# A change to a kernel

A Trainium2 kernel in raw Bass. Each change is traced through the code before it is run; then its result is given, and at the end why.

## The inputs

From the reference program:

~~~python
kernel_name = 'mk_seq_postln_d1_jaxref_r8_55fa6e'
~~~

The reference program's inputs, by name, type and shape:

~~~text
L0_attn_h_t: float32 [1, 2048, 128]
L0_attn_W_DQ: float32 [128, 32]
L0_attn_b_DQ: float32 [32]
L0_attn_W_UQ: float32 [32, 1024]
L0_attn_b_UQ: float32 [1024]
L0_attn_W_DKV: float32 [128, 32]
L0_attn_b_DKV: float32 [32]
L0_attn_W_UK: float32 [32, 1024]
L0_attn_b_UK: float32 [1024]
L0_attn_W_UV: float32 [32, 1024]
L0_attn_b_UV: float32 [1024]
L0_attn_W_QR: float32 [32, 256]
L0_attn_b_QR: float32 [256]
L0_attn_W_KR: float32 [128, 32]
L0_attn_b_KR: float32 [32]
L0_attn_W_O: float32 [1024, 128]
L0_attn_b_O: float32 [128]
L0_ffn_w_gate: int32 [384, 128]
L0_ffn_w_up: int32 [384, 128]
L0_ffn_w_down: int32 [128, 384]
~~~

## The kernel

This version passes the check below. Parts that the changes do not touch are left out, as marked.

~~~python
import numpy as np
import concourse.bass as bass
from concourse import mybir
from contextlib import ExitStack
F32 = mybir.dt.float32
F32R = mybir.dt.float32r
I32 = mybir.dt.int32
BF16 = mybir.dt.bfloat16
ALU = mybir.AluOpType
ACT = mybir.ActivationFunctionType
AX = mybir.AxisListType
def attention_ffn(nc, x, xT, latw, qw, wqr4, vw, bo, ffw, out, HEADS):
    P = 128
    S = x.shape[0]
    D = x.shape[1]
    R = wqr4.shape[2]
    FEAT = 2 * R
    QB = 512
    NJ = S // QB
    NB = HEADS * NJ
    QT = QB // P
    KT = S // P
    STEPS = KT // 2
    HALF = S // 2
# ... lines 25 to 31 stand in the diff
    OC = D + 2
    H = ffw.shape[1] // 3
    HT = H // P
    SCALE = 1.0 / float(np.sqrt(P + R))
    WSCALE = float(np.float32(1.0 / 127.0))
    EPS = 1e-5
    assert UNITS == STEPS and D == P and x.shape[1] == P
    ctx = ExitStack()
    with ctx:
        def sb(name, shape, dt=F32):
            return ctx.enter_context(nc.sbuf_tensor(name, shape, dt))
        def ps(name, shape):
            return ctx.enter_context(nc.psum_tensor(name, shape, F32))
        def sem(name):
            return ctx.enter_context(nc.semaphore(name))
        xT_sb = sb("xT_sb", [P, S])
        resid = sb("resid", [P, KT, D])
        bo_sb = sb("bo_sb", [P, D])
# ... lines 50 to 58 left out
        wlat_sb, blat_sb = views(latw_sb, (2, 4 * R),
                                 (2,))
        qw_sb = sb("qw_sb", list(qw.shape))
        uq4_sb, ukb_sb, buq_sb, qbias = views(
            qw_sb, (HEADS, 4 * R),
            (HEADS, R + 1),
            (HEADS,),
            (HEADS,))
        vw_sb = sb("vw_sb", list(vw.shape))
        uv2_sb, wo_sb = views(vw_sb, (HEADS, CR),
# ... lines 69 to 76 stand in the diff
        mhalf = sb("mhalf", [P, KT])
        k_hi2 = sb("k_hi2", [P, S], F32R)
        k_lo2 = sb("k_lo2", [P, S], F32R)
        k_lo1 = sb("k_lo1", [FEAT + 2, S], F32R)
        cq_hl = sb("cq_hl", [P, S], F32R)
        vals = sb("vals", [P, KT, P], F32R)
        vals_b = sb("vals_b", [P, KT, FEAT], BF16)
        wqf = sb("wqf", [P, HEADS, FEAT])
        wq = sb("wq", [P, HEADS, FEAT], F32R)
        wq_now = sb("wq_now", [P, 2 * FEAT], F32R)
        qb_now = sb("qb_now", [P, 1])
        uwf = sb("uwf", [P, HEADS])
        uw = sb("uw", [P, HEADS], F32R)
        uconst = sb("uconst", [P, HEADS])
        u = sb("u", [P, HEADS * KT])
        ub = sb("ub", [P, HEADS])
        wvof = sb("wvof", [CR, HEADS, OC])
        wvo_hi = sb("wvo_hi", [CR, HEADS, OC], F32R)
        wvo_lo = sb("wvo_lo", [CR, HEADS, OC], F32R)
        q_hl = [sb(f"q_hl{j}", [P, QB], F32R) for j in range(NJ)]
        q_hm = [sb(f"q_hm{j}", [FEAT + 2, QB], F32R) for j in range(NJ)]
        mx_part = [sb(f"mx_part{j}", [P, QT, 4]) for j in range(2)]
        mx = sb("mx", [P, QT])
        mxu = sb("mxu", [P, QT])
        shift = sb("shift", [P, QT])
        shift_hl = sb("shift_hl", [P, QT, 2], F32R)
        NPH = 4
        p_hi = [sb(f"p_hi{n}", [P, 2 * QB], F32R) for n in range(NPH)]
# ... lines 105 to 112 stand in the diff
        ctx_ps = ps("ctx_ps", [P, QB])
        misc = ps("misc", [P, QB])
        outp = misc[:, :].rearrange("p (t c) -> p t c", t=2)
        stats = sb("stats", [P, KT, 6])
# ... lines 117 to 121 left out
        h_f = sb("h_f", [P, HT, QB])
        hidden_hi = (k_hi2, k_lo2)
        h_hi = [t[:, 0:HT * QB].rearrange("p (k q) -> p k q", k=HT) for t in hidden_hi]
        h_lo_sb = sb("h_lo_sb", [P, 2, HT, QB], F32R)
        h_lo = [h_lo_sb[:, n] for n in range(2)]
        sil = sb("sil", [P, HT, QB])
        in_k = sem("in_k")
        in_t = [sem(f"in_t{c}") for c in range(NJ)]
        in_q = sem("in_q")
        in_r = sem("in_r")
        in_v = sem("in_v")
        in_x = sem("in_x")
# ... lines 134 to 139 stand in the diff
        dve_k = sem("dve_k")
        lo1_ok = sem("lo1_ok")
        pe_c = sem("pe_c")
        act_c = sem("act_c")
        dve_c = sem("dve_c")
        pe_w = sem("pe_w")
        act_w = sem("act_w")
        dve_w = sem("dve_w")
        u_ok = sem("u_ok")
        wvo_ok = sem("wvo_ok")
        wq_ok = sem("wq_ok")
# ... lines 151 to 154 left out
        unit_max = sem("unit_max")
# ... lines 156 to 160 left out
        phi_ok = sem("phi_ok")
        pf_ok = sem("pf_ok")
        plo_dve = sem("plo_dve")
        plo_pool = sem("plo_pool")
# ... lines 165 to 170 stand in the diff
        added = sem("added")
        ffw_ok = sem("ffw_ok")
        ln = sem("ln")
        pool_ln = sem("pool_ln")
        x1T_ps = sem("x1T_ps")
        x1T_ok = sem("x1T_ok")
        x1lo_ok = sem("x1lo_ok")
        gate_ok = sem("gate_ok")
        up_ok = sem("up_ok")
        sil_ok = sem("sil_ok")
# ... lines 181 to 187 stand in the diff
        resid_v = x.rearrange("(t p) d -> p t d", p=P)
        out_v = out.rearrange("(t p) d -> p t d", p=P)
        def chunk(c):
            return slice(c * QB, (c + 1) * QB)
        def blocks(eng, body):
            body(0, 0)
            with eng.Fori(0, HEADS - 1) as t:
                for c in range(1, NJ + 1):
                    body(t, c)
            for c in range(NB - NJ + 1, NB):
                body(HEADS - 1, c - NB + NJ)
        def is_block(t, c):
            return not isinstance(t, int) or 0 <= NJ * t + c < NB
        def is_first(t, c):
            return isinstance(t, int) and NJ * t + c == 0
        def is_last(t):
            return isinstance(t, int) and t == HEADS - 1
        def nth(t, c):
            return t * NJ + c
# ... lines 207 to 210 left out
        def wait_lo(eng, t, c, s):
            c, s = c + s // STEPS, s % STEPS
            pool = len([k for k in POOL_STEPS if k <= s])
            n = len(POOL_STEPS)
            if s in POOL_STEPS:
                eng.wait_ge(plo_pool, t * (NJ * n) + (c * n + pool))
# ... lines 217 to 221 left out
        def first_use(t, c):
            return c == 1 and not isinstance(t, int)
        def step_index(t, c, s):
            return NJ * STEPS * t + c * STEPS + s if isinstance(t, int) else STEPS * NJ
        def head_of(t, c):
            return t + c // NJ
        def gate_t(k):
# ... lines 229 to 239 stand in the diff
        CONST_ALL = 12
        LN_VAR = 2 * QT
        LN_ALL = LN_VAR + QT
        @block.sync
        def _(sp):
            sp.dma_start(latw_sb[:, :], latw).then_inc(in_k, 16)
            for c in range(NJ):
                sp.dma_start(xT_sb[:, chunk(c)], xT[:, chunk(c)]).then_inc(in_t[c], 16)
                if c == 1:
                    sp.dma_start(qw_sb[:, :], qw).then_inc(in_q, 16)
                    sp.dma_start(wqf[:, :, R:FEAT], wqr4).then_inc(in_r, 16)
            sp.dma_start(resid[:, :, :], resid_v).then_inc(in_x, 16)
# ... lines 252 to 254 left out
            for j in range(NJ):
                sp.wait_ge(ln, (NJ + j + 1) * LN_ALL)
                sp.dma_start(out_v[:, j * QT:(j + 1) * QT, :], resid[:, j * QT:(j + 1) * QT, :]).then_inc(out_ok, 16)
            sp.wait_ge(out_ok, 16 * NJ)
        @block.gpsimd
        def _(pool):
            nc.gpsimd.memset(ones[:, :], 1.0).then_inc(const, 1)
            nc.gpsimd.memset(ident[:, :], 0.0).then_inc(const, 1)
            nc.gpsimd.memset(mhalf[:, :], -0.5).then_inc(const, 1)
            nc.gpsimd.memset(vals[:, :, SUM:LO].bitcast(F32), 0.0).then_inc(const, 1)
            nc.gpsimd.memset(vals[:, :, SUM2:P].bitcast(F32), 0.0).then_inc(const, 1)
            nc.gpsimd.memset(vals_b[:, :, SUM:FEAT], 0.0).then_inc(const, 1)
            nc.gpsimd.memset(wvof[:, :, D:OC], 0.0).then_inc(const, 1)
            pool.wait_ge(const, 7)
            nc.gpsimd.memset(vals[:, :, SUM:SUM + 1].bitcast(F32), 1.0).then_inc(const, 1)
            nc.gpsimd.memset(vals_b[:, :, SUM:SUM + 1], 1.0).then_inc(const, 1)
            pool.wait_ge(const, 9)
            nc.gpsimd.memset(wvof[SUM:SUM + 1, :, DEN:DEN + 1], 1.0).then_inc(const, 1)
            pool.wait_ge(const, 10)
            nc.gpsimd.memset(wvof[SUM2:CR, :, DEN:DEN + 1], 1.0).then_inc(const, 1)
            pool.wait_ge(const, 11)
            nc.gpsimd.affine_select(out=ident[:, :], in_=ident[:, :], compare_op=ALU.not_equal, fill=1.0,
                                    base=0, pattern=[[-1, P]], channel_multiplier=1).then_inc(const, 1)
# ... lines 278 to 280 left out
            nc.gpsimd.tensor_copy(twice(wq_now), wq[:, 0:1, :].to_broadcast([P, 2, FEAT])).then_inc(wq_ok, 1)
            pool.wait_ge(act_w, 5)
            pool.wait_ge(in_q, 16)
            nc.gpsimd.tensor_copy(qb_now[:, :], qbias[:, 0:1]).then_inc(wq_ok, 1)
            pool.wait_ge(in_x, 32)
            nc.gpsimd.tensor_tensor(resid[:, :, :], resid[:, :, :],
                                    bo_sb[:, :].unsqueeze(1).to_broadcast([P, KT, D]), ALU.add).then_inc(pool_r, 1)
# ... lines 288 to 290 left out
            nc.gpsimd.tensor_copy(wf_hi[:, :], wffn[:, :]).then_inc(ffw_ok, 1)
            pool.wait_ge(ffw_ok, 2)
            nc.gpsimd.tensor_tensor(wf_lo[:, :], wffn[:, :], wf_hi[:, :], ALU.subtract).then_inc(ffw_ok, 1)
            def rsqrt(n):
                cols = slice((n % NJ) * QT, (n % NJ + 1) * QT)
                pool.wait_ge(ln, n * LN_ALL + LN_VAR)
# ... lines 297 to 304 stand in the diff
                            wait_used(pool, t, c, s)
                        nc.gpsimd.tensor_tensor(p_lo[s % NPH][:, :], p_f[s % NPF][:, :], p_hi[s % NPH][:, :],
                                                ALU.subtract).then_inc(plo_pool, 1)
                    if s == STEPS - 2 and is_first(t, c):
                        pool.wait_ge(act_w, ACT_W_ALL)
                        nc.gpsimd.tensor_copy(wvo_hi[:, :, :], wvof[:, :, :]).then_inc(wvo_ok, 1)
                        pool.wait_ge(wvo_ok, 1)
                        nc.gpsimd.tensor_tensor(wvo_lo[:, :, :], wvof[:, :, :], wvo_hi[:, :, :],
                                                ALU.subtract).then_inc(wvo_ok, 1)
                    if s == STEPS - 2 and c == 1 and not isinstance(t, int):
                        pool.wait_ge(qlo_ok, t * NJ + NJ)
                        nc.gpsimd.tensor_copy(twice(wq_now),
                                              wq[:, bass.ds(t + 1, 1), :].to_broadcast([P, 2, FEAT])).then_inc(wq_ok, 1)
                        nc.gpsimd.tensor_copy(qb_now[:, :], qbias[:, bass.ds(t + 1, 1)]).then_inc(wq_ok, 1)
# ... lines 319 to 337 stand in the diff
                src = score[c // 2][:, (c % 2) * QB:(c % 2 + 1) * QB]
                nc.scalar.activation(k_hi2[:, chunk(c)], src, ACT.Identity, bias=blat_sb[:, 1:2]).then_inc(act_k, 1)
            def latent_queries(c):
                act.wait_ge(pe_c, c + 1)
                src = mscore[:, (c % 2) * QB:(c % 2 + 1) * QB]
                nc.scalar.activation(cq_hl[:, chunk(c)], src, ACT.Identity, bias=blat_sb[:, 0:1]).then_inc(act_c, 1)
            for c in range(NJ):
                if c < 2:
                    latent_queries(c)
                if c == 2:
                    act.wait_ge(pe_w, 1)
                    wqp = misc[:, 0:HEADS * (R + 1)].rearrange("p (h c) -> p h c", h=HEADS)
                    nc.scalar.copy(wqf[:, :, 0:R], wqp[:, :, 0:R]).then_inc(act_w, 1)
                    nc.scalar.copy(uwf[:, :], wqp[:, :, R]).then_inc(act_w, 1)
                    act.wait_ge(pe_w, 2)
                    act.wait_ge(in_q, 16)
                    for r in range(2):
                        nc.scalar.copy(qbias[FEAT * r:FEAT * r + R, :], ctx_ps[0:R, 0:HEADS]).then_inc(act_w, 1)
                    nc.scalar.copy(uconst[:, :], ctx_ps[:, HEADS:2 * HEADS]).then_inc(act_w, 1)
                keys(c)
            def queries(t, c):
                j = c % NJ
                act.wait_ge(proj_ok, nth(t, c) + 1)
                nc.scalar.activation(q_hl[j][:, :], misc[:, :], ACT.Identity, bias=qb_now[:, 0:1]).then_inc(qhi_ok, 1)
                nc.scalar.activation(q_hm[j][0:FEAT, :], misc[0:FEAT, :], ACT.Identity, bias=qb_now[0:FEAT, 0:1]).then_inc(qhi_ok, 1)
            def shift_row(t, c):
                act.wait_ge(row_ok, nth(t, c) + 1)
# ... lines 365 to 374 stand in the diff
                act.wait_ge(pe_w, 3 + n)
                vp = ctx_ps[:, :].rearrange("p (t c) -> p t c", t=KT // 2)
                kt = slice(n * KT // 2, (n + 1) * KT // 2)
                nc.scalar.copy(vals[:, kt, HI:HI + R], vp[:, :, 0:R]).then_inc(act_w, 1)
                nc.scalar.copy(vals[:, kt, LO:LO + R], vp[:, :, R:2 * R]).then_inc(act_w, 1)
                nc.scalar.copy(vals_b[:, kt, 0:R], vp[:, :, 0:R]).then_inc(act_w, 1)
            act.wait_ge(dve_k, NJ)
            for c in range(NJ):
                nc.scalar.copy(k_lo1[0:FEAT, chunk(c)], k_lo2[0:FEAT, chunk(c)]).then_inc(lo1_ok, 1)
            shift_row(0, 0)
            def output_weights(n):
                act.wait_ge(pe_w, 6 + n)
                nc.scalar.copy(wvof[:, n * HH:(n + 1) * HH, 0:D],
                               misc[0:CR, :].rearrange("p (h d) -> p h d", h=HH)).then_inc(act_w, 1)
            def body(t, c):
                for s in range(STEPS):
                    if s == 1 and not (isinstance(t, int) and NJ * t + c == 0):
                        context(t, c - 1)
                    act.wait_ge(score_ok, nstep(t, c, s) + 1)
                    if step_index(t, c, s) >= NPH:
                        act.wait_ge(pvhi_ok, nstep(t, c, s) - (NPH - 1))
# ... lines 396 to 401 stand in the diff
                        output_weights(s - 3)
                    if s == 6 and is_block(t, c + 1):
                        shift_row(t, c + 1)
                    if s == STEPS - 1 and is_last(t):
                        transposed(c - 1)
            def transposed(j):
                act.wait_ge(x1T_ps, j + 1)
# ... lines 409 to 430 stand in the diff
                src = score[c // 2][:, (c % 2) * QB:(c % 2 + 1) * QB]
                nc.vector.scalar_tensor_tensor(out=k_lo2[:, chunk(c)], in0=src, scalar=blat_sb[:, 1:2],
                                               in1=k_hi2[:, chunk(c)], op0=ALU.add, op1=ALU.subtract).then_inc(dve_k, 1)
            def latent_queries(c):
                dve.wait_ge(act_c, c + 1)
                src = mscore[:, (c % 2) * QB:(c % 2 + 1) * QB]
                nc.vector.scalar_tensor_tensor(out=cq_hl[lo, chunk(c)], in0=src[lo, :], scalar=blat_sb[lo, 0:1],
                                               in1=cq_hl[lo, chunk(c)], op0=ALU.add, op1=ALU.subtract).then_inc(dve_c, 1)
            dve.wait_ge(in_k, 16)
            for c in range(NJ):
                if c < 2:
                    latent_queries(c)
                if c == 1:
                    dve.wait_ge(in_q, 16)
                    nc.vector.tensor_tensor(ub[:, :], buq_sb[:, :], ukb_sb[:, :, R], ALU.mult).then_inc(u_ok, 1)
                if c == 2:
                    dve.wait_ge(act_w, 2)
# ... lines 448 to 451 left out
                    for r in (1, 3):
                        part = slice(R * r, R * (r + 1))
                        nc.vector.tensor_tensor(wq[part, :, :], wqf[part, :, :], wq[part, :, :], ALU.subtract).then_inc(dve_w, 1)
                        nc.vector.tensor_tensor(uw[part, :], uwf[part, :], uw[part, :], ALU.subtract).then_inc(dve_w, 1)
                keys(c)
            def queries(t, c):
                j = c % NJ
                dve.wait_ge(qhi_ok, nth(t, c) * 2 + 2)
                nc.vector.scalar_tensor_tensor(out=q_hl[j][lo, :], in0=misc[lo, :], scalar=qb_now[lo, 0:1], in1=q_hl[j][lo, :],
                                               op0=ALU.add, op1=ALU.subtract).then_inc(qlo_ok, 1)
            def unit(t, c, k, src=mscore):
                for i in range(2):
                    col = (k % 2) * 2 + i
                    dve.wait_ge(unit_ok, nhalf(t, c, k, i) + 1)
                    nc.vector.reduce_max(mx_part[(c + k // UNITS) % 2][:, k % UNITS // 2, col:col + 1],
                                         src[:, i * QB:(i + 1) * QB], AX.X).then_inc(unit_max, 1)
            def shifts(t, c):
                j, b = c % NJ, nth(t, c)
                off = head_of(t, c) * KT + j * QT
                uj = u[:, off:off + QT] if isinstance(off, int) else u[:, bass.ds(off, QT)]
                dve.wait_ge(unit_max, nhalf(t, c, UNITS, 0))
                nc.vector.reduce_max(mx[:, :], mx_part[c % 2][:, :, :], AX.X).then_inc(mchain, 1)
                dve.wait_ge(mchain, b * 4 + 1)
                nc.vector.tensor_tensor(mxu[:, :], mx[:, :], uj, ALU.add).then_inc(mchain, 1)
                dve.wait_ge(mchain, b * 4 + 2)
                nc.vector.tensor_tensor(shift[:, :], uj, mxu[:, :], ALU.subtract).then_inc(mchain, 1)
# ... lines 478 to 480 left out
                nc.vector.tensor_tensor(shift_hl[:, :, 1], shift[:, :], shift_hl[:, :, 0], ALU.subtract).then_inc(shift_ok, 1)
            def add_context(t, c, half):
                j, n = c % NJ, nth(t, c) * 2 + half
                dve.wait_ge(outp_ok, n + 1)
                rd = rden[:, 2 * half:2 * half + 2]
                nc.vector.reciprocal(rd, outp[:, :, DEN]).then_inc(den_ok, 1)
                dve.wait_ge(den_ok, n + 1)
                for i in range(2):
                    tile = j * QT + 2 * half + i
# ... lines 490 to 500 stand in the diff
                    dve.wait_ge(pe_w, 5)
                    nc.vector.tensor_tensor(u[:, :].rearrange("p (h t) -> p h t", h=HEADS),
                                            ctx_ps[:, 0:KT * HEADS].rearrange("p (t h) -> p h t", h=HEADS),
                                            uconst[:, :].unsqueeze(2).to_broadcast([P, HEADS, KT]), ALU.add).then_inc(u_ok, 1)
# ... lines 505 to 508 left out
            def body(t, c):
                for s in range(STEPS):
                    if s == 5 and is_block(t, c + 1):
                        shifts(t, c + 1)
                    k = s + AHEAD
                    if is_block(t, c + k // UNITS):
                        unit(t, c, k)
                    if s not in POOL_STEPS:
# ... lines 517 to 519 left out
                        nc.vector.tensor_tensor(p_lo[s % NPH][:, :], p_f[s % NPF][:, :], p_hi[s % NPH][:, :],
                                                ALU.subtract).then_inc(plo_dve, 1)
                    if s == 2 and is_block(t, c + 2):
                        queries(t, c + 2)
                    if s == 0 and not (isinstance(t, int) and NJ * t + c == 0):
                        context(t, c - 1)
                    if s in (3, 4) and not (isinstance(t, int) and NJ * t + c == 0):
                        add_context(t, c - 1, s - 3)
                    if s == STEPS - 1 and is_last(t):
                        transposed(c - 1)
                    if s == 5 and is_last(t):
                        dve.wait_ge(added, nth(t, c) * QT)
                        statistics(c - 1)
                    if s == 6 and is_last(t):
# ... lines 534 to 540 stand in the diff
            def statistics(n):
# ... lines 542 to 547 stand in the diff
            def normalise(n):
                j = n % NJ
                dve.wait_ge(pool_ln, 2 * n + 2)
# ... lines 551 to 588 stand in the diff
            pe.wait_ge(in_k, 16)
            for c in range(NJ):
                if c == 2:
                    pe.wait_ge(in_q, 16)
                    for h in range(HEADS):
                        last = nc.tensor.matmul(misc[:, h * (R + 1):(h + 1) * (R + 1)],
                                                uq4_sb[:, h, :], ukb_sb[:, h, :],
                                                start=True, stop=True)
                    last.then_inc(pe_w, 1)
                    for h in range(HEADS):
                        nc.tensor.matmul(ctx_ps[0:R, h:h + 1], ukb_sb[:, h, 0:R], buq_sb[:, h:h + 1], start=True, stop=True)
                    pe.wait_ge(u_ok, 1)
                    pe.wait_ge(const, CONST_ALL)
                    nc.tensor.matmul(ctx_ps[:, HEADS:2 * HEADS], ones[:, :], ub[:, :], start=True, stop=True).then_inc(pe_w, 1)
                pe.wait_ge(in_t[c], 16)
                if c < 2:
                    latent_queries(c)
                nc.tensor.matmul(score[c // 2][:, (c % 2) * QB:(c % 2 + 1) * QB], wlat_sb[:, 1, :], xT_sb[:, chunk(c)],
                                 start=True, stop=True).then_inc(pe_k, 1)
            pe.wait_ge(dve_c, 2)
            for c in range(2, NJ):
                latent_queries(c)
            def project(t, c):
                if c % NJ == 0:
                    pe.wait_ge(wq_ok, head_of(t, c) * 2 + 2)
# ... lines 614 to 621 left out
            def rows(t, c):
                pe.wait_ge(shift_ok, nth(t, c) + 1)
                for q in range(QT):
                    last = nc.tensor.matmul(misc[0:2, q * P:(q + 1) * P], shift_hl[:, q, :], ident_r[:, :],
                                            start=True, stop=True)
                last.then_inc(row_ok, 1)
            def scores(j, s):
                for a in range(2):
# ... lines 630 to 632 left out
                    last = nc.tensor.matmul(o, k_lo1[:, kt], q_hm[j][:, :], start=False, stop=True)
                last.then_inc(score_ok, 1)
            def contract(t, c, s):
                k = s % STEPS
                pe.wait_ge(phi_ok, nstep(t, c, s) + 1)
                for a in range(2):
                    last = nc.tensor.matmul(ctx_ps[:, :], vals[:, 2 * k + a, :], p_hi[k % NPH][:, a * QB:(a + 1) * QB],
                                            start=(k == 0 and a == 0), stop=False)
                last.then_inc(pvhi_ok, 1)
            def contract_lo(t, c, s):
# ... lines 643 to 645 left out
                for kk in (k - 1, k):
                    for a in range(2):
                        last = nc.tensor.matmul(ctx_ps[FEAT * a:FEAT * (a + 1), :], vals_b[:, 2 * kk + a, :],
                                                p_lo[kk % NPH][:, a * QB:(a + 1) * QB],
                                                start=False, stop=(kk == STEPS - 1))
                last.then_inc(pvlo_ok, 1)
            def project_context(t, c, half):
                hd = head_of(t, c)
                w_hi, w_lo = (w[:, hd, :] if isinstance(hd, int) else
                              w[:, bass.ds(hd, 1), :].rearrange("p a d -> p (a d)") for w in (wvo_hi, wvo_lo))
# ... lines 656 to 664 stand in the diff
                    o = (t % (KT // 2)) * 2 * R
                    nc.tensor.matmul(ctx_ps[:, o:o + R], k_hi2[0:R, t * P:(t + 1) * P], ident_r[0:R, 0:R],
                                     start=True, stop=True)
                    last = nc.tensor.matmul(ctx_ps[:, o + R:o + 2 * R], k_lo2[0:R, t * P:(t + 1) * P], ident_r[0:R, 0:R],
                                            start=True, stop=True)
                last.then_inc(pe_w, 1)
            def output_weights(n):
                for h in range(HH):
                    last = nc.tensor.matmul(misc[0:CR, h * D:(h + 1) * D], uv2_sb[:, n * HH + h, :],
                                            wo_sb[:, n * HH + h, :], start=True, stop=True)
# ... lines 675 to 680 stand in the diff
                if n == UNITS:
                    pe.wait_ge(qlo_ok, 2)
# ... lines 683 to 690 stand in the diff
                    values(0)
                if n == 2:
                    pe.wait_ge(dve_c, 2)
                    project(0, 1)
                if n == 3:
                    pe.wait_ge(act_w, 8)
                    values(1)
                if n == 5:
                    pe.wait_ge(dve_c, NJ)
                    pe.wait_ge(act_w, 11)
                    for t in range(KT):
# ... lines 702 to 711 stand in the diff
                first = isinstance(t, int) and NJ * t + c == 0
                for s in range(STEPS):
                    k = s + AHEAD
                    if s == 2 and is_block(t, c + 2):
                        pe.wait_ge(row_in, nth(t, c) + 1)
                        project(t, c + 2)
                    if s == 6 and is_block(t, c + 1):
                        if first:
                            pe.wait_ge(act_w, ACT_W_ALL)
                        else:
                            pe.wait_ge(added, nth(t, c) * QT)
                        rows(t, c + 1)
                    if is_block(t, c + k // UNITS):
                        if k % UNITS == 0:
                            pe.wait_ge(qlo_ok, nth(t, c + k // UNITS) + 1)
                        for i in range(2):
                            pe.wait_ge(unit_max, nhalf(t, c, k, i) - 1)
                            half_unit((c + k // UNITS) % NJ, k % UNITS, i)
                    nxt = c + (s + 1) // STEPS
# ... lines 731 to 742 stand in the diff
                            contract_lo(t, cc, LO_AT[s])
                    if s == 3 and first:
                        pe.wait_ge(in_v, 16)
                        pe.wait_ge(qlo_ok, 3)
                        output_weights(0)
                    if s == 4 and first:
                        pe.wait_ge(act_w, ACT_W_ALL - 1)
                        output_weights(1)
                    if s in (3, 4) and not first:
                        if s == 3:
                            pe.wait_ge(ctxlo_ok, nth(t, c))
                            if first_use(t, c):
                                pe.wait_ge(wvo_ok, 2)
                            if is_last(t) and c >= 2:
                                pe.wait_ge(x1lo_ok, c - 1)
                            elif is_block(t, c + 2):
                                pe.wait_ge(qlo_ok, nth(t, c + 2) + 1)
                            else:
                                pe.wait_ge(row_in, nth(t, c) + 1)
                        else:
                            pe.wait_ge(added, nth(t, c - 1) * QT + 2)
                        project_context(t, c - 1, s - 3)
                    if s == STEPS - 1 and is_last(t):
                        if is_block(t, c + 1):
                            pe.wait_ge(row_in, nth(t, c) + 2)
                        transpose(c - 1)
            def transpose(j):
                pe.wait_ge(ln, (j + 1) * LN_ALL)
                for q in range(QT):
                    last = nc.tensor.transpose(misc[:, q * P:(q + 1) * P], resid[:, j * QT + q, :], ident[:, :])
                last.then_inc(x1T_ps, 1)
# ... lines 774 to 789 stand in the diff
                        w = slice(off + k * P, off + (k + 1) * P)
                        nc.tensor.matmul(dst, wf_hi[:, w], x1_hi[:, chunk(j)], start=True, stop=False)
# ... lines 792 to 813 stand in the diff
def kernel(**inputs):
    import concourse.bacc as bacc
    from concourse.bass_utils import run_bass_kernel_spmd
    a = {n.replace("L0_attn_", "").replace("L0_ffn_", ""): np.asarray(v) for n, v in inputs.items()}
# ... lines 818 to 822 left out
    def cat(*parts):
        return np.concatenate(parts, axis=-1)
# ... lines 825 to 830 left out
    def load(*parts):
        return np.concatenate([p.reshape(p.shape[0], -1) for p in parts], axis=1)
# ... lines 833 to 855 left out
~~~

## The check

Each version is built for the chip and then run in the instruction-level simulator with its race detector on. The run must end, and the outputs must be finite and agree with the reference within bounds. A version can fail by a data race, a semaphore race, a deadlock, NaN or inf, wrong values, a read of memory that it has not written, or a refusal by the build. The simulator fills memory that was never written with NaN and refuses most reads of bytes that still belong to an earlier tile.

## Change 1, to the kernel above

~~~diff
--- before.py
+++ after.py
@@ -25,7 +25,7 @@
     UNITS = 2 * QT
     AHEAD = UNITS + 3
     LO_AT = {3: 1, 5: 3, 7: 5, 0: 7}
-    POOL_STEPS = (2, 4, 5)
+    POOL_STEPS = (3, 4, 5)
     HI, SUM, LO, SUM2 = 0, R, 2 * R, 3 * R
     CR = SUM2 + 1
     DEN = D
@@ -69,8 +69,8 @@
                               (HEADS, D))
         wint = sb("wint", [P, 2 * H + HT * D], I32)
         wffn = sb("wffn", [P, 2 * H + HT * D])
-        wf_hi = sb("wf_hi", [P, 2 * H + HT * D], F32R)
-        wf_lo = sb("wf_lo", [P, 2 * H + HT * D], F32R)
+        wf_hl = sb("wf_hl", [P, 2, 2 * H + HT * D], F32R)
+        wf_hi, wf_lo = wf_hl[:, 0], wf_hl[:, 1]
         ident = sb("ident", [P, P])
         ident_r = sb("ident_r", [P, P], F32R)
         ones = sb("ones", [P, P])
@@ -105,8 +105,9 @@
         p_lo = [sb(f"p_lo{n}", [P, 2 * QB], BF16) for n in range(NPH)]
         NPF = 4
         p_f = [sb(f"p_f{n}", [P, 2 * QB]) for n in range(NPF)]
-        ctx_hi = sb("ctx_hi", [CR, QB], F32R)
-        ctx_lo = sb("ctx_lo", [CR, QB], F32R)
+        ctx_low = sb("ctx_low", [R + 1, QB])
+        ctx_f = sb("ctx_f", [R + 1, QB])
+        ctx_hl = sb("ctx_hl", [CR, QB], F32R)
         rden = sb("rden", [P, QT])
         score = [ps(f"score{n}", [P, 2 * QB]) for n in range(2)]
         mscore = ps("mscore", [P, HALF])
@@ -134,6 +135,7 @@
         in_f = sem("in_f")
         const = sem("const")
         ident_ok = sem("ident_ok")
+        filled = sem("filled")
         pool_r = sem("pool_r")
         pe_k = sem("pe_k")
         act_k = sem("act_k")
@@ -165,6 +167,8 @@
         pvhi_ok = sem("pvhi_ok")
         pvlo_ok = sem("pvlo_ok")
         ctx_ok = sem("ctx_ok")
+        ctxsum_ok = sem("ctxsum_ok")
+        ctxhi_ok = sem("ctxhi_ok")
         ctxlo_ok = sem("ctxlo_ok")
         outp_ok = sem("outp_ok")
         den_ok = sem("den_ok")
@@ -181,7 +185,9 @@
         h_ok = sem("h_ok")
         hhi_ok = sem("hhi_ok")
         hlo_ok = sem("hlo_ok")
+        hlo_last = sem("hlo_last")
         down_ok = sem("down_ok")
+        y_hi = sem("y_hi")
         y_ok = sem("y_ok")
         out_ok = sem("out_ok")
         block = ctx.enter_context(nc.Block())
@@ -229,11 +235,18 @@
             return (score[0][:, 0:QB], score[0][:, QB:2 * QB], score[1][:, 0:QB])[k]
         def up_t(k):
             return (score[1][:, QB:2 * QB], mscore[:, 0:QB], mscore[:, QB:2 * QB])[k]
-        def down_t(j):
-            return ctx_ps[:, :]
-        EARLY = [score[0], score[1], mscore]
-        early = [EARLY[n % len(EARLY)] for n in range(AHEAD)]
+        def down_t(q):
+            return (ctx_ps, misc)[q // 2][:, (q % 2) * 2 * D:(q % 2 + 1) * 2 * D].rearrange("p (n d) -> p n d", n=2)
+        EARLY = (0, 1, 2, 0, 1, 2, 0, 1, 2, 1, 2)
+        early = [(score[0], score[1], mscore)[n] for n in EARLY]
+        def early_before(n):
+            return max([m for m in range(n) if EARLY[m] == EARLY[n]], default=None)
         WARM = 8
+        WARM_SPLIT = 10
+        NORM_AT = 1
+        CTX_HI_AT = 1
+        LAST_IN = (2, 1)
+        WARM_HIDDEN = 10
         HH = HEADS // 2
         DVE_W_ALL = 6
         ACT_W_ALL = 13
@@ -297,8 +310,22 @@
                 nc.gpsimd.tensor_scalar(veps[:, cols], mv[:, cols, 1], EPS, None, ALU.add).then_inc(pool_ln, 1)
                 pool.wait_ge(pool_ln, 2 * n + 1)
                 nc.gpsimd.tensor_tensor(rstd[:, cols], veps[:, cols], mhalf[:, cols], ALU.pow).then_inc(pool_ln, 1)
+            def context_lo(t, c):
+                pool.wait_ge(ctxhi_ok, nth(t, c) + 1)
+                pool.wait_ge(plo_pool, (len(POOL_STEPS) * NJ) * t + len(POOL_STEPS) * (c + 1))
+                if is_first(t, c):
+                    pool.wait_ge(wvo_ok, 2)
+                elif c == 1 and not isinstance(t, int):
+                    pool.wait_ge(wq_ok, t * 2 + 4)
+                elif is_last(t) and c > 0:
+                    pool.wait_ge(pool_ln, 2 * c)
+                nc.gpsimd.tensor_tensor(ctx_hl[LO:CR, :], ctx_f[:, :], ctx_hl[0:R + 1, :], ALU.subtract).then_inc(ctxlo_ok, 1)
             def body(t, c):
                 for s in range(STEPS):
+                    if s == CTX_HI_AT + 1 and not is_first(t, c):
+                        context_lo(t, c - 1)
+                    if s == POOL_STEPS[0] and not is_first(t, c):
+                        pool.wait_ge(ctxlo_ok, nth(t, c))
                     if s in POOL_STEPS:
                         pool.wait_ge(pf_ok, nstep(t, c, s) + 1)
                         if step_index(t, c, s) >= NPH:
@@ -319,19 +346,23 @@
                     if s == STEPS - 2 and is_last(t):
                         rsqrt(c - 1)
             blocks(pool, body)
-            rsqrt(NJ - 1)
+            context_lo(HEADS - 1, NJ - 1)
+            pool.wait_ge(ctxlo_ok, NB)
             for j in range(NJ):
                 for k in range(HT):
+                    if (j, k) == (NJ - 1, HT - 1):
+                        break
                     pool.wait_ge(hhi_ok, j * HT + k + 1)
                     if j >= 2:
-                        pool.wait_ge(down_ok, j - 1)
+                        pool.wait_ge(down_ok, 2 * (j - 1))
                     nc.gpsimd.tensor_tensor(h_lo[j % 2][:, k, :], h_f[:, k, :], h_hi[j % 2][:, k, :],
                                             ALU.subtract).then_inc(hlo_ok, 1)
-                if j >= 1:
-                    rsqrt(NJ + j - 1)
+                rsqrt(NJ + j - 1)
             rsqrt(2 * NJ - 1)
         @block.scalar
         def _(act):
+            act.wait_ge(const, CONST_ALL)
+            nc.scalar.activation(ident_r[:, :], ident[:, :], ACT.Identity).then_inc(ident_ok, 1)
             act.wait_ge(in_k, 16)
             def keys(c):
                 act.wait_ge(pe_k, c + 1)
@@ -365,10 +396,13 @@
                 nc.scalar.copy(q_hm[c % NJ][FEAT:FEAT + 2, :], misc[0:2, :]).then_inc(row_in, 1)
             def context(t, c):
                 act.wait_ge(pvlo_ok, t * (NJ * STEPS // 2) + (c + 1) * (STEPS // 2))
-                nc.scalar.copy(ctx_hi[:, :], ctx_ps[0:CR, :]).then_inc(ctx_ok, 1)
+                nc.scalar.copy(ctx_low[:, :], ctx_ps[LO:CR, :]).then_inc(ctx_ok, 1)
+            def context_hi(t, c):
+                act.wait_ge(ctxsum_ok, nth(t, c) + 1)
+                nc.scalar.copy(ctx_hl[0:R + 1, :], ctx_f[:, :]).then_inc(ctxhi_ok, 1)
+            latent_queries(2)
             queries(0, 0)
-            for c in range(2, NJ):
-                latent_queries(c)
+            latent_queries(3)
             for n in range(2):
                 if n == 1:
                     queries(0, 1)
@@ -396,6 +430,8 @@
                         wait_lo(act, t, c, s - NPH)
                     nc.scalar.activation(p_hi[s % NPH][:, :], score[s % 2][:, :], ACT.Exp, scale=SCALE).then_inc(phi_ok, 1)
                     nc.scalar.activation(p_f[s % NPF][:, :], score[s % 2][:, :], ACT.Exp, scale=SCALE).then_inc(pf_ok, 1)
+                    if s == CTX_HI_AT and not is_first(t, c):
+                        context_hi(t, c - 1)
                     if s == 2 and is_block(t, c + 2):
                         queries(t, c + 2)
                     if s in (3, 4) and is_first(t, c):
@@ -409,22 +445,23 @@
                 nc.scalar.copy(x1_hi[:, chunk(j)], misc[:, :]).then_inc(x1T_ok, 1)
             blocks(act, body)
             context(HEADS - 1, NJ - 1)
+            context_hi(HEADS - 1, NJ - 1)
             for j in range(NJ):
-                if j == 1:
-                    transposed(NJ - 1)
                 for k in range(HT):
+                    if (j, k) == LAST_IN:
+                        transposed(NJ - 1)
                     act.wait_ge(gate_ok, j * HT + k + 1)
                     nc.scalar.activation(sil[:, k, :], gate_t(k), ACT.Silu).then_inc(sil_ok, 1)
                 for k in range(HT):
                     act.wait_ge(h_ok, j * HT + k + 1)
                     if j >= 2:
-                        act.wait_ge(down_ok, j - 1)
+                        act.wait_ge(down_ok, 2 * (j - 1))
                     nc.scalar.copy(h_hi[j % 2][:, k, :], h_f[:, k, :]).then_inc(hhi_ok, 1)
         @block.vector
         def _(dve):
             dve.wait_ge(const, CONST_ALL)
-            nc.vector.tensor_copy(ident_r[:, :], ident[:, :]).then_inc(ident_ok, 1)
-            nc.vector.memset(k_lo1[FEAT:FEAT + 2, :].bitcast(F32), 1.0).then_inc(ident_ok, 1)
+            nc.vector.memset(k_lo1[FEAT:FEAT + 2, :].bitcast(F32), 1.0).then_inc(filled, 1)
+            nc.vector.memset(ctx_hl[SUM:LO, :].bitcast(F32), 0.0).then_inc(filled, 1)
             lo = slice(FEAT, 2 * FEAT)
             def keys(c):
                 dve.wait_ge(act_k, c + 1)
@@ -490,11 +527,11 @@
                     nc.vector.scalar_tensor_tensor(out=resid[:, tile, :], in0=outp[:, i, 0:D],
                                                    scalar=rden[:, 2 * half + i:2 * half + i + 1], in1=resid[:, tile, :],
                                                    op0=ALU.mult, op1=ALU.add).then_inc(added, 1)
+            latent_queries(2)
             queries(0, 0)
+            latent_queries(3)
             for n in range(AHEAD):
                 unit(0, 0, n, early[n])
-                if n in (0, 1):
-                    latent_queries(n + 2)
                 if n == 4:
                     queries(0, 1)
                 if n == UNITS - 1:
@@ -534,7 +571,7 @@
                         normalise(c - 1)
             def context(t, c):
                 dve.wait_ge(ctx_ok, nth(t, c) + 1)
-                nc.vector.tensor_tensor(ctx_lo[:, :], ctx_ps[0:CR, :], ctx_hi[:, :], ALU.subtract).then_inc(ctxlo_ok, 1)
+                nc.vector.tensor_tensor(ctx_f[:, :], ctx_ps[0:R + 1, :], ctx_low[:, :], ALU.add).then_inc(ctxsum_ok, 1)
             def transposed(j):
                 dve.wait_ge(x1T_ok, j + 1)
                 nc.vector.tensor_tensor(x1_lo[:, chunk(j)], misc[:, :], x1_hi[:, chunk(j)], ALU.subtract).then_inc(x1lo_ok, 1)
@@ -542,6 +579,9 @@
                 j = n % NJ
                 for q in range(j * QT, (j + 1) * QT):
                     nc.vector.bn_stats(stats[:, q, :], resid[:, q, :]).then_inc(ln, 1)
+                variances(n)
+            def variances(n):
+                j = n % NJ
                 dve.wait_ge(ln, n * LN_ALL + QT)
                 for q in range(j * QT, (j + 1) * QT):
                     nc.vector.bn_aggr(mv[:, q, :], stats[:, q, :]).then_inc(ln, 1)
@@ -551,38 +591,56 @@
                 for q in range(j * QT, (j + 1) * QT):
                     nc.vector.tensor_scalar(resid[:, q, :], resid[:, q, :], mv[:, q, 0:1], rstd[:, q:q + 1],
                                             ALU.subtract, ALU.mult).then_inc(ln, 1)
-            def result(j):
-                tokens = resid[:, j * QT:(j + 1) * QT, :]
-                dve.wait_ge(down_ok, j + 1)
-                dve.wait_ge(ln, (j + 1) * LN_ALL)
-                nc.vector.tensor_tensor(tokens, down_t(j).rearrange("p (q d) -> p q d", q=QT), tokens, ALU.add).then_inc(y_ok, 1)
-                dve.wait_ge(y_ok, j + 1)
-                statistics(NJ + j)
-                normalise(NJ + j)
+            def result(j, parts):
+                for n in range(parts):
+                    dve.wait_ge(down_ok, 2 * j + 2 * (n + 1) // parts)
+                    dve.wait_ge(ln, (j + 1) * LN_ALL)
+                    for w in range(2):
+                        for half in range(n * 2 // parts, (n + 1) * 2 // parts):
+                            tokens = resid[:, j * QT + 2 * half:j * QT + 2 * half + 2, :]
+                            sums = (ctx_ps, misc)[half][:, :].rearrange("p (q n d) -> p q n d", q=2, n=2)[:, :, w, :]
+                            if w:
+                                dve.wait_ge(y_hi, 2 * j + half + 1)
+                            nc.vector.tensor_tensor(tokens, sums, tokens, ALU.add).then_inc(y_ok if w else y_hi, 1)
+                    dve.wait_ge(y_ok, 2 * j + 2 * (n + 1) // parts)
+                    for q in range(j * QT + n * QT // parts, j * QT + (n + 1) * QT // parts):
+                        nc.vector.bn_stats(stats[:, q, :], resid[:, q, :]).then_inc(ln, 1)
+                variances(NJ + j)
             blocks(dve, body)
             context(HEADS - 1, NJ - 1)
-            for half in range(2):
-                add_context(HEADS - 1, NJ - 1, half)
-            dve.wait_ge(added, NB * QT)
-            statistics(NJ - 1)
-            normalise(NJ - 1)
             for j in range(NJ):
-                if j == 1:
-                    transposed(NJ - 1)
                 for k in range(HT):
+                    if (j, k) == LAST_IN:
+                        transposed(NJ - 1)
                     dve.wait_ge(sil_ok, j * HT + k + 1)
                     dve.wait_ge(up_ok, j * HT + k + 1)
                     if j:
                         dve.wait_ge(hlo_ok, (j - 1) * HT + k + 1)
                     nc.vector.tensor_tensor(h_f[:, k, :], up_t(k), sil[:, k, :], ALU.mult).then_inc(h_ok, 1)
+                    if (j, k) == (NJ - 1, HT - 1):
+                        dve.wait_ge(hhi_ok, NJ * HT)
+                        dve.wait_ge(down_ok, 2 * (j - 1))
+                        nc.vector.tensor_tensor(h_lo[j % 2][:, k, :], h_f[:, k, :], h_hi[j % 2][:, k, :],
+                                                ALU.subtract).then_inc(hlo_last, 1)
+                    if k == NORM_AT and j:
+                        normalise(NJ + j - 2)
+                if j == 0:
+                    for half in range(2):
+                        add_context(HEADS - 1, NJ - 1, half)
+                    dve.wait_ge(added, NB * QT)
+                    statistics(NJ - 1)
                 if j:
-                    result(j - 1)
-            result(NJ - 1)
+                    result(j - 1, 1)
+            normalise(2 * NJ - 2)
+            result(NJ - 1, 2)
+            normalise(2 * NJ - 1)
         @block.tensor
         def _(pe):
+            def warm(dst, count):
+                for n in range(count):
+                    nc.tensor.matmul(dst[:, 0:P], ones[:, :], ones[:, :], start=True, stop=True)
             pe.wait_ge(const, 1)
-            for n in range(WARM):
-                nc.tensor.matmul(misc[:, 0:P], ones[:, :], ones[:, :], start=True, stop=True)
+            warm(misc, WARM)
             def latent_queries(c):
                 nc.tensor.matmul(mscore[:, (c % 2) * QB:(c % 2 + 1) * QB], wlat_sb[:, 0, :], xT_sb[:, chunk(c)],
                                  start=True, stop=True).then_inc(pe_c, 1)
@@ -656,9 +714,8 @@
                 for i in range(2):
                     q = slice((2 * half + i) * P, (2 * half + i + 1) * P)
                     o = outp[:, i, 0:OC]
-                    nc.tensor.matmul(o, ctx_hi[:, q], w_hi, start=True, stop=False)
-                    nc.tensor.matmul(o, ctx_hi[:, q], w_lo, start=False, stop=False)
-                    last = nc.tensor.matmul(o, ctx_lo[:, q], w_hi, start=False, stop=True)
+                    nc.tensor.matmul(o, ctx_hl[:, q], w_hi, start=True, stop=False)
+                    last = nc.tensor.matmul(o, ctx_hl[0:R + 1, q], w_lo[0:R + 1], start=False, stop=True)
                 last.then_inc(outp_ok, 1)
             def values(n):
                 for t in range(n * KT // 2, (n + 1) * KT // 2):
@@ -675,6 +732,8 @@
                 last.then_inc(pe_w, 1)
             pe.wait_ge(dve_c, 1)
             project(0, 0)
+            pe.wait_ge(act_w, 5)
+            warm(ctx_ps, WARM_SPLIT)
             pe.wait_ge(qlo_ok, 1)
             pe.wait_ge(dve_k, NJ)
             for n in range(AHEAD):
@@ -683,8 +742,8 @@
                 if early[n] is mscore:
                     pe.wait_ge(dve_c, NJ)
                 for i in range(2):
-                    if n >= len(EARLY):
-                        pe.wait_ge(unit_max, 2 * (n - len(EARLY)) + i + 1)
+                    if early_before(n) is not None:
+                        pe.wait_ge(unit_max, 2 * early_before(n) + i + 1)
                     half_unit(n // UNITS, n % UNITS, i, early[n])
                 if n == 0:
                     pe.wait_ge(act_w, 5)
@@ -702,10 +761,10 @@
                         last = nc.tensor.matmul(ctx_ps[:, t * HEADS:(t + 1) * HEADS], cq_hl[:, t * P:(t + 1) * P], uw[:, :],
                                                 start=True, stop=True)
                     last.then_inc(pe_w, 1)
-            rows(0, 0)
+                if n == AHEAD - 2:
+                    rows(0, 0)
             pe.wait_ge(row_in, 1)
             pe.wait_ge(lo1_ok, NJ)
-            pe.wait_ge(unit_max, 2 * AHEAD)
             scores(0, 0)
             pe.wait_ge(u_ok, 2)
             def body(t, c):
@@ -731,12 +790,14 @@
                     if is_block(t, nxt):
                         if s == STEPS - 1:
                             pe.wait_ge(row_in, nth(t, c + 1) + 1)
-                        if not (first and s == 0):
+                        if first and s == 0:
+                            pe.wait_ge(unit_max, 2 * AHEAD)
+                        else:
                             pe.wait_ge(pf_ok, nstep(t, c, s))
                         scores(nxt % NJ, (s + 1) % STEPS)
                     if not (first and s == 0):
                         if s == 1 and not first:
-                            pe.wait_ge(ctxlo_ok, nth(t, c))
+                            pe.wait_ge(ctxsum_ok, nth(t, c))
                         cc = c - 1 if s == 0 else c
                         contract(t, cc, (s - 1) % STEPS)
                         if s in LO_AT:
@@ -774,16 +835,14 @@
             blocks(pe, body)
             contract(HEADS - 1, NJ - 1, STEPS - 1)
             contract_lo(HEADS - 1, NJ - 1, STEPS - 1)
-            pe.wait_ge(x1lo_ok, NJ - 1)
-            pe.wait_ge(ctxlo_ok, NB)
-            project_context(HEADS - 1, NJ - 1, 0)
-            pe.wait_ge(added, (NB - 1) * QT + 2)
-            project_context(HEADS - 1, NJ - 1, 1)
             pe.wait_ge(ffw_ok, 3)
             pe.wait_ge(pf_ok, NB * STEPS)
             def gate_up(j):
                 pe.wait_ge(x1lo_ok, j + 1)
                 for k in range(HT):
+                    if (j, k) == LAST_IN:
+                        pe.wait_ge(y_ok, 2)
+                        transpose(NJ - 1)
                     if j:
                         pe.wait_ge(h_ok, (j - 1) * HT + k + 1)
                     for off, dst, done in ((0, gate_t(k), gate_ok), (H, up_t(k), up_ok)):
@@ -792,22 +851,37 @@
                         nc.tensor.matmul(dst, wf_lo[:, w], x1_hi[:, chunk(j)], start=False, stop=False)
                         nc.tensor.matmul(dst, wf_hi[:, w], x1_lo[:, chunk(j)], start=False, stop=True).then_inc(done, 1)
             def down(j):
-                pe.wait_ge(hlo_ok, j * HT + HT)
-                if j:
-                    pe.wait_ge(y_ok, j)
+                if j == NJ - 1:
+                    pe.wait_ge(h_ok, j * HT + 1)
+                    warm(score[0], WARM_HIDDEN)
+                pe.wait_ge(hlo_ok, j * HT + HT - (j == NJ - 1))
+                if j == NJ - 1:
+                    pe.wait_ge(hlo_last, 1)
+                if j == 0:
+                    pe.wait_ge(added, NB * QT)
+                else:
+                    pe.wait_ge(y_ok, 2 * j)
+                    pe.wait_ge(x1lo_ok, NJ)
                 for q in range(QT):
                     tok = slice(q * P, (q + 1) * P)
-                    o = down_t(j)[:, q * D:(q + 1) * D]
+                    o = down_t(q)
                     for k in range(HT):
                         w = slice(2 * H + k * D, 2 * H + (k + 1) * D)
-                        nc.tensor.matmul(o, h_hi[j % 2][:, k, tok], wf_hi[:, w], start=(k == 0), stop=False)
-                        nc.tensor.matmul(o, h_hi[j % 2][:, k, tok], wf_lo[:, w], start=False, stop=False)
-                        last = nc.tensor.matmul(o, h_lo[j % 2][:, k, tok], wf_hi[:, w], start=False, stop=(k == HT - 1))
-                last.then_inc(down_ok, 1)
+                        if k < HT - 1:
+                            nc.tensor.matmul(o, h_hi[j % 2][:, k, tok], wf_hl[:, :, w], start=(k == 0), stop=False)
+                        last = nc.tensor.matmul(o[:, 0, :], h_lo[j % 2][:, k, tok], wf_hi[:, w], start=False, stop=False)
+                        if k == HT - 1:
+                            last = nc.tensor.matmul(o, h_hi[j % 2][:, k, tok], wf_hl[:, :, w], start=False, stop=True)
+                    if q % 2 == 1:
+                        last.then_inc(down_ok, 1)
             for j in range(NJ):
-                if j == 1:
-                    transpose(NJ - 1)
                 gate_up(j)
+                if j == 0:
+                    pe.wait_ge(x1lo_ok, NJ - 1)
+                    pe.wait_ge(ctxlo_ok, NB)
+                    project_context(HEADS - 1, NJ - 1, 0)
+                    pe.wait_ge(added, (NB - 1) * QT + 2)
+                    project_context(HEADS - 1, NJ - 1, 1)
                 if j:
                     down(j - 1)
             down(NJ - 1)
~~~

### Trace

1. Hunks in order.
- `POOL_STEPS` goes from (2,4,5) to (3,4,5).
- `wf_hi` and `wf_lo` become views of `wf_hl`.
- `ctx_hi`/`ctx_lo` are replaced by `ctx_low`, `ctx_f` ([R+1, QB]) and `ctx_hl` ([CR, QB]).
- New semaphores: `filled`, `ctxsum_ok`, `ctxhi_ok`, `hlo_last`, `y_hi`.
- `down_t(q)` spans `ctx_ps` and `misc`; `EARLY` becomes an 11-entry table; new constants.
- Pool: `context_lo` is new, the tail `rsqrt` calls move, the last `h_lo` is skipped.
- ACT: writes `ident_r`; prologue order is `latent_queries(2)`, `queries(0,0)`, `latent_queries(3)`; `context` copies `ctx_ps[LO:CR]`; `context_hi` is new; `transposed(NJ-1)` moves to `LAST_IN`.
- DVE: two memsets increment `filled`; `context` adds into `ctx_f`; `result`, `normalise` and `add_context` are reordered.
- PE: `warm`, a two-matmul `project_context`, `early_before` waits, `rows(0,0)` at n = 9, new `gate_up`/`down` waits.

2. Sizes. From slices `R*r` for r in (1,3) and `lo = slice(FEAT, 2*FEAT)` on 128 partitions: R = 32, FEAT = 64, LO = 64, CR = 97. QT = 4, UNITS = STEPS = 8, KT = 16, S = 2048, NJ = 4, AHEAD = 11, which matches the 11 entries of `EARLY`. `gate_t` has three entries, so HT = 3. LN_VAR = 8, LN_ALL = 12.

3. Who waits on `filled`? It is declared and incremented twice, by `memset(k_lo1[FEAT:FEAT + 2, :]...)` and `memset(ctx_hl[SUM:LO, :]...)`. No added line waits on it. Before the change the `k_lo1` memset incremented `ident_ok`. No printed line waits on `ident_ok`. `ident_ok` now reaches only 1, from ACT, against 2 before; the printed lines do not show whether a wait of 2 remains, so the verdict cannot rest on it.

4. Is the `k_lo1` memset still ordered before PE reads it in `scores`? PE waits `pe.wait_ge(dve_k, NJ)` and `lo1_ok`. `dve_k` is incremented by later DVE instructions in `keys`. The Trainium skill, page "PSUM — Partial Sum Buffer", gives the VectorE queue as strict FIFO, which is issue order. The order therefore rests on the `dve_k` increments of DVE compute instructions behind the memset, with no semaphore of the memset itself. This is therefore no race.

5. The `ctx_hl[SUM:LO]` memset covers partitions 32 to 63. ACT's `context_hi` writes `ctx_hl[0:R + 1]`, so partition 32 is written twice. ACT waits `ctxsum_ok`, which DVE increments a whole block later. PE reads partitions 33 to 63 after `ctxlo_ok`. As in step 4, a later DVE increment, here `ctxsum_ok`, covers the memset. All 97 partitions are written: 0–32 by ACT, 33–63 by the memset, 64–96 by pool.

6. Legality of `context_lo`: `tensor_tensor(ctx_hl[LO:CR, :], ctx_f[:, :], ctx_hl[0:R + 1, :], subtract)` on GpSimd, all SBUF, both inputs from partition 0, output from partition 64, 33 partitions. DVE `context` has one PSUM input and one SBUF input, both at partition 0. ACT reads PSUM partitions 64–96 and writes from 0. The Trainium skill does not say that a shifted output is refused; no printed rule is broken.

7. Context chain, block 0 to block 1 (t = 0, c = 1). PE s = 0 ends `contract_lo`, giving `pvlo_ok` = 4. ACT at s = 1 runs `context` (`ctx_ok` = 1). DVE's `context` stands at s = 0 and waits `ctx_ok` ≥ 1, so ACT and DVE do not meet on the `ctx_ps` bank. ACT reaching s = 1 needs its s = 0, which waits `wait_lo` for step 4 of block 0, a pool step already done. ACT s = 1 then waits `score_ok` (issued at PE s = 0) and `wait_lo` step 5, pool, done; then `context_hi` waits `ctxsum_ok` ≥ 1. PE s = 1 waits `ctxsum_ok` ≥ nth(0,1) = 1 before overwriting `ctx_ps`. No cycle appears.

8. Reuse of the context buffers. ACT rewrites `ctx_low` after `pvlo_ok` of the next block, which follows PE's `ctxsum_ok` wait. DVE rewrites `ctx_f` after `ctx_ok`, after that `pvlo_ok`, after PE's s = 3 `ctxlo_ok` wait, so pool's and ACT's reads are complete. ACT rewrites `ctx_hl[0:33]` after `ctxsum_ok`, chained through `pvlo_ok` of PE instructions later than `project_context`; the Trainium skill, page "PSUM — Partial Sum Buffer", states that matmuls complete in program order. Closed.

9. Pool waits in `context_lo`. `plo_pool` ≥ 12t + 3(c+1): for block 0 this is 3, reached by then. `wvo_ok` 2 is set in block 0 at s = 6. With argument c = 1 in the loop, `wq_ok` ≥ 2t + 4: two from the prologue plus two at body c = 1, s = 6, which precedes body c = 2. For the last head, argument c = 1 needs `pool_ln` ≥ 2 from `rsqrt(0)` in body c = 1; argument 3 needs 6 from `rsqrt(2)`. All are met.

10. Prologue. ACT `latent_queries(2)` waits `pe_c` ≥ 3, which PE issues after `dve_c` ≥ 2; DVE gives that in its c < 2 trips. `warm(ctx_ps)` follows `act_w` ≥ 5, the last ACT read of that bank. `early_before`: n = 9 uses `score[1]`, last used at n = 7, wait 15 and 16; n = 10 uses `mscore` after n = 8. `scores(0,0)` writes `score[0]`, last read by unit 6 (`unit_max` 13, 14), covered by the wait of 16. `rows(0,0)` at n = 9 needs `shift_ok` from DVE near n = 7 (lines left out) and overwrites `misc` after `qlo_ok` ≥ 2 at n = 8. `score[1]` is guarded by `unit_max` ≥ 22.

11. A PSUM conflict in the prologue? ACT's `latent_queries(3)` reads `mscore` bank 1 while DVE's `latent_queries(2)` reads bank 0; DVE's (3) waits `act_c` ≥ 4. No shared bank.

12. The `ln` count in the tail. Entering it `ln` = 36. DVE j = 0: `statistics(3)` gives 44; pool `rsqrt(3)` waits 44. j = 1: `normalise(3)` 48, `result(0,1)` 52, then 56; `rsqrt(4)` waits 56. The pattern holds to `normalise(6)` 84, `result(3,2)` 92, `normalise(7)` 96, matching `sp.wait_ge(ln, 96)`.

13. Tail liveness. Pool `rsqrt(3)` precedes `hlo` for j = 1; DVE j = 1 needs of Pool `hlo_ok` ≤ 3 and, in `normalise(3)`, `pool_ln` ≥ 8. PE order: `gate_up(1)`, `down(0)` (`hlo_ok` 3, `added`), `gate_up(2)` with `transpose(3)` at k = 1 after `y_ok` ≥ 2 and `ln` ≥ 48. ACT and DVE `transposed(3)` stand at (2,1); `down(1)` waits `y_ok` 2 and `x1lo_ok` 4 before writing `misc`. DVE j = 2, k = 1 `normalise(4)` needs `pool_ln` 10, given after `hlo` j = 1. Pool j = 2 waits `down_ok` 2. `down(3)` waits `hlo_ok` 11, which is the pool total, and `hlo_last`. `warm(score[0])` after `h_ok` ≥ 10 covers only gate 0; columns 0–127 are gate 0's bank, read by Silu before that `h_ok`. Closed.

14. `down` accumulation. Two q share a bank with disjoint columns; the second `start=True` clears bits after the first group is finished. The output is 256 fp32 columns inside one bank. `result` adds w = 0 then w = 1, ordered by `y_hi`.

15. Weighing. The counts and banks traced close. The riskiest changes are the two memsets on `filled`, ordered only through later DVE increments such as `pe.wait_ge(dve_k, NJ)`, and the changed count of `ident_ok`. Neither fault is certain from the printed lines; the forecast is a pass.

Verdict before the run: it passes the check (chance of passing: 57 in 100).

### Result

The version failed with a data race.

~~~text
RaceCondition: Serialization hazard (Pool instruction with Q7 core 4 writing SBUF partitions 64-79 then Pool instruction with Q7 core 0 writing SBUF partitions 64-79): the earlier instruction is Pool instruction #28 and engine Pool is only synchronized with Pool instructions through #27 when the current instruction issues; two Q7 cores both reading, or both writing, the same 16 SBUF partitions at the same time can corrupt data and hang the Pool engine (seen on trn2 hardware). Make the Pool engine wait for the earlier instruction's completion before it issues the current one.
Earlier instruction:
I-116 :  PL TensorTensor wait:S[wvo_ok]>=1 out=[dt.float32r@wvo_lo_set:[[1040, 97], [1, 1040]]] in=[dt.float32@wvof_set:[[1040, 97], [1, 1040]], dt.float32r@wvo_hi_set:[[1040, 97], [1, 1040]]] op=AluOpType.subtract  update:S[wvo_ok]++1
Current instruction:
I-132 :  PL TensorTensor wait:S[plo_pool]>=R[Pool_tmp_129] out=[dt.float32r@ctx_hl_set+32768:[[512, 33], [1, 512]]] in=[dt.float32@ctx_f_set:[[512, 33], [1, 512]], dt.float32r@ctx_hl_set:[[512, 33], [1, 512]]] op=AluOpType.subtract  update:S[ctxlo_ok]++1
~~~

## Trying a fix

The message pairs the prologue subtraction into `wvo_lo` (Pool #28, update of `wvo_ok`) with `context_lo` writing `ctx_hl`. The first starts at partition 0, so core 4 writes 64-79; the second starts at `LO` = 64, so core 0 writes them. The added `context_lo` set it off: its guard `is_first(t, c)` needs an integer `t`, but block 0 is finished from loop `body(t, 1)`, which calls `context_lo(t, 0)` with `t` a register. The other calls have `t = HEADS - 1`, so `wvo_ok` 2 is never waited for. `plo_pool` covers only step 5; the two `wvo` instructions follow at step 6. Step 9 took that wait as issued. The repair must issue it at argument `c == 0` with a register `t`. The `wq_ok` and `pool_ln` branches fit their calls; no other printed call shows this slip.

~~~diff
--- before.py
+++ after.py
@@ -314,5 +314,5 @@
                 pool.wait_ge(ctxhi_ok, nth(t, c) + 1)
                 pool.wait_ge(plo_pool, (len(POOL_STEPS) * NJ) * t + len(POOL_STEPS) * (c + 1))
-                if is_first(t, c):
+                if c == 0 and not isinstance(t, int):
                     pool.wait_ge(wvo_ok, 2)
                 elif c == 1 and not isinstance(t, int):
~~~

Pool now waits for both `wvo_ok` increments before the first `context_lo`. Both are issued in block 0, so the wait cannot deadlock, and on later trips the count of 2 already stands. Before the other calls the last Pool work is covered by `plo_pool`, `wq_ok` or `pool_ln`. The remaining risk is a later fault that this early stop hid, in the loop's buffer reuse or the rewritten tail; the traced counts there close. Chance of passing: 77 in 100.

The patched version passed the check.

The pass confirms that the missing wait on `wvo_ok` was the fault; the patched version was not run on a chip. The patch cures it and gives up only the overlap of the first `context_lo` with the `wvo_lo` subtract. A wait right after that subtract in `body(0, 0)` would also do. Two slips: "prologue subtraction" stands in `body(0, 0)`, step 6; "The other calls have `t = HEADS - 1`" omits the register calls `context_lo(t, 1)` to `(t, 3)`.

## Why change 1 failed

The deciding rule comes from the message: two Q7 cores must not both write, or both read, the same 16 partitions at once, even in different tensors. The Trainium skill, "GPSIMD Engine Reference", says consecutive Pool instructions do not hold cores back. The original kernel has the `wvo_lo` line but no `context_lo`; its printed Pool instructions that start at a partition other than 0 are `memset`s set apart by waits on `const`. On trn2 such a meeting has been seen to corrupt data and hang the engine; whether the cores meet depends on timing.

The trace in hindsight. Step 9 went wrong: "`wvo_ok` 2 is set in block 0 at s = 6", closed by "All are met." It tested whether each wait could be satisfied and assumed the wait was emitted. The "(t = 0, c = 1)" of step 7 is right as a run-time value, but in that call `t` is a register, so `is_first(t, 0)` is false when the code is built. `blocks` gives an integer `t` only to `body(0, 0)`, which skips `context_lo`, and to the last head.

Step 6 saw the shifted output and closed on "no printed rule is broken", without looking at the preceding Pool instruction. The branch list itself, with waits for different kinds of earlier Pool instruction, showed what the author was ordering.

The risks ranked in step 15, the `filled` memsets and `ident_ok`, stand unchanged in the patched version and did not fail the check. The `ln` counts in step 12 hold.

To carry over. When a wait sits under a Python test such as `isinstance(t, int)`, evaluate that test at each call site, with the hardware loop variable where the call lies inside `Fori`, before checking the wait's value. For a new GpSimd instruction, count the cores from the start partition of each operand and compare them with the Pool instructions that may still be running. Where different cores would both write, or both read, the same 16 partitions, or one would read what another writes, confirm that a wait or an explicit drain that covers the earlier instruction is emitted.
